# A change to a kernel

A Trainium2 kernel in raw Bass. Each change is traced through the code before it is run; then its result is given, and at the end why.

## The inputs

From the reference program:

~~~python
kernel_name = 'mk_vit_tower_d1_tok_img256_r4_30f2f9'
~~~

The reference program's inputs, by name, type and shape:

~~~text
x: float32 [4, 64, 64, 64]
L0_tok_qkv_w: float32 [192, 64]
L0_tok_qkv_b: float32 [192]
L0_tok_proj_w: float32 [64, 64]
L0_tok_proj_b: float32 [64]
L0_attn_W_dbc: float32 [64, 48]
L0_attn_W_dt: float32 [16, 64]
L0_attn_b_dt: float32 [64]
L0_attn_A_log: float32 [64, 16]
L0_attn_D: float32 [64]
L0_ffn_router_w: float32 [32, 64]
L0_ffn_router_b: float32 [32]
L0_ffn_W1: float32 [32, 64, 16]
L0_ffn_b1: float32 [32, 16]
L0_ffn_W2: float32 [32, 16, 64]
L0_ffn_b2: float32 [32, 64]
~~~

## The kernel

This version passes the check below. Parts that the changes do not touch are left out, as marked.

~~~python
from contextlib import ExitStack
import concourse.bass as bass
from concourse import mybir
F32 = mybir.dt.float32
I32 = mybir.dt.int32
BF16 = mybir.dt.bfloat16
ALU = mybir.AluOpType
ACT = mybir.ActivationFunctionType
AX = mybir.AxisListType
P = 128
C = 64
NH, HD = 8, 8
SIDE = 64
L = SIDE * SIDE
BATCH = 4
HALVES = 2
# ... lines 17 to 19 left out
WIN = 64
NS = 16
RANK = 16
NE, HID = 32, 16
BIG = 1e30
SCALE = float(HD) ** -0.5
LN_EPS = 1e-5
SCAN_EPS = 1e-12
TAIL = 64
BLK = 448
BLOCKS = (L - TAIL) // BLK
SLOW = 2
EXP_ZERO = -104.0
K_IDENT = 0
# ... lines 34 to 44 left out
def vit_layer(nc, x, qkv_w, qkv_b, proj_w, proj_b, w_dbc, w_dt, b_dt, a_log, d_skip,
              router_w, router_b, w1, b1, w2, b2, consts, out):
    ctx = ExitStack()
    with ctx:
        def sb(name, shape, dt=F32):
            return ctx.enter_context(nc.sbuf_tensor(name, shape, dt))
        def sem(name):
            return ctx.enter_context(nc.semaphore(name))
        psum = ctx.enter_context(nc.psum_tensor("psum", [P, 8, 512], F32))
        banks = [psum[:, i, :] for i in range(8)]
        kc = sb("kc", [P, K_END])
        h_all = sb("h_all", [P, SLOTS, C])
        big_a = sb("big_a", [P, HALVES * L])
        big_b = sb("big_b", [P, HALVES * L])
        big_c = sb("big_c", [P, HALVES * L])
        u_all = sb("u_all", [P, HALVES * L])
# ... lines 61 to 63 left out
        bv_col = sb("bv_col", [P, 1])
        wd = sb("wd", [P, RANK + 2 * NS])
        w_delta = sb("w_delta", [P, P])
        b_col = sb("b_col", [P, 1])
        d_col = sb("d_col", [P, 1])
# ... lines 69 to 74 stand in the diff
        with ExitStack() as st1:
            def sb1(name, shape, dt=F32):
                return st1.enter_context(nc.sbuf_tensor(name, shape, dt))
            w_qkv_t = sb1("w_qkv_t", [P, 3 * C])
            wdt = sb1("wdt", [RANK, C])
            wd_t = sb1("wd_t", [RANK, P])
# ... lines 81 to 84 left out
            rot = sb1("rot", [P, 2, 2, 8, 2, 32])
# ... lines 86 to 88 left out
            rbias = sb1("rbias", [P, 2, 8])
            rb_t = sb1("rb_t", [P, 8])
            scan_in, wd_zeroed, a_done = sem("scan_in"), sem("wd_zeroed"), sem("a_done")
            wdt_turned, wdt_copied, wd_done, wd_copied = (
                sem("wdt_turned"), sem("wdt_copied"), sem("wd_done"), sem("wd_copied"))
            kc_in, w_in, bqk_in, row_in = sem("kc_in"), sem("w_in"), sem("bqk_in"), sem("row_in")
# ... lines 95 to 121 stand in the diff
                    dup(sp, a_neg, a_log, scan_in)
                    sp.dma_start(wdt[:, :], w_dt).then_inc(scan_in, 16)
                @block.scalar
                def _(act):
                    for d in range(2):
                        act.dma_start(wraw[:, d, :], qkv_w[0:2 * C, :]).then_inc(w_in, 16)
                        act.dma_start(wraw2[:, d, :], qkv_w[2 * C:3 * C, :]).then_inc(w_in, 16)
                        act.dma_start(praw[:, d, :], proj_w).then_inc(w_in, 16)
# ... lines 130 to 148 stand in the diff
                @block.gpsimd
                def _(pool):
                    for qk in range(2):
                        for eta in range(2):
                            for w in range(2):
                                src = qkv_b[qk * C:qk * C + C].rearrange(
                                    "(h e d o) -> h e d o", e=2, d=4, o=1)[:, eta]
                                p0 = eta * 64 + w * 32
                                pool.dma_start(bqk[p0:p0 + 32, qk:qk + 1], src).then_inc(bqk_in, 16)
                    pool.memset(rot[:, :, :, :, :, :], 0.0).then_inc(zeroed, 1)
# ... lines 159 to 164 left out
                    for qk in range(2):
                        for eta in range(2):
                            def part(src):
                                v = src[:, qk * C:qk * C + C].rearrange("p (h e d) -> p h e d", e=2, d=4)
                                return v[:, :, eta, :].unsqueeze(1).broadcast_to([P, 8, 8, 4])
                            def trig(at):
                                v = kc[:, at:at + 32].rearrange("p (v d) -> p v d", d=4)
                                return v.unsqueeze(2).broadcast_to([P, 8, 8, 4])
                            dst = [rtmp[:, i].rearrange("p v (h d) -> p v h d", d=4) for i in range(2)]
                            pool.tensor_tensor(dst[0], part(w_qkv_t), trig(K_COSR), ALU.mult).then_inc(rot_made, 1)
                            pool.tensor_tensor(dst[1], part(w_swap), trig(K_SINR), ALU.mult).then_inc(rot_made, 1)
                            done += 2
                            pool.wait_ge(rot_made, done)
                            for w in range(2):
                                q = slice(64 * w, 64 * w + 64)
                                i = pool.tensor_tensor(rot[q, qk, eta, :, w, :], rtmp[q, 0], rtmp[q, 1], ALU.add)
# ... lines 181 to 185 left out
                def _(pe):
                    pe.wait_ge(kc_in, 16)
                    pe.wait_ge(w_in, 16 * 6)
                    pe.transpose(banks[2][:, 0:P], wraw[:, :, :], ident)
                    pe.transpose(banks[2][:, P:P + C], wraw2[:, :, :], kc[0:C, 0:C])
                    pe.transpose(banks[2][:, P + C:2 * P], praw[:, :, :], kc[0:C, 0:C]).then_inc(wt_done, 1)
                    pe.wait_ge(bqk_in, 16 * 8)
                    pe.matmul(banks[3][:, 0:2], kc[:, K_SWAP:K_SWAP + P], bqk[:, :],
                              start=True, stop=True).then_inc(wt_done, 1)
# ... lines 195 to 230 stand in the diff
                    dve.wait_ge(wt_done, 1)
                    dve.tensor_copy(w_qkv_t[:, :], banks[2][:, 0:3 * C]).then_inc(wt_copied, 1)
                    for w in range(2):
                        q = slice(64 * w, 64 * w + 64)
                        dve.tensor_copy(w_proj[q, q], banks[2][q, 3 * C:4 * C]).then_inc(wt_copied, 1)
                    dve.wait_ge(wt_copied, 3)
                    for w in range(2):
                        q = slice(64 * w, 64 * w + 64)
# ... lines 239 to 244 left out
                    dve.tensor_copy(bqk_swap[:, :], banks[3][:, 0:2]).then_inc(prep, 1)
                    dve.wait_ge(prep, 3)
                    done = 3
                    for qk in range(2):
                        dve.tensor_scalar(rb_t[:, :], kc[:, K_COSC:K_COSC + 8], bqk[:, qk:qk + 1],
                                          SCALE if qk == 0 else 1.0, ALU.mult, ALU.mult).then_inc(prep, 1)
                        dve.tensor_scalar(rbias[:, qk, :], kc[:, K_SINC:K_SINC + 8], bqk_swap[:, qk:qk + 1],
                                          SCALE if qk == 0 else 1.0, ALU.mult, ALU.mult).then_inc(prep, 1)
                        done += 2
                        dve.wait_ge(prep, done)
                        dve.tensor_tensor(rbias[:, qk, :], rbias[:, qk, :], rb_t[:, :], ALU.add).then_inc(prep, 1)
# ... lines 256 to 273 stand in the diff
                    dve.wait_ge(wd_zeroed, 1)
                    for b in range(2):
                        q = slice(64 * b, 64 * b + 64)
                        dve.tensor_copy(w_delta[q, q], banks[1][q, 0:C]).then_inc(wd_copied, 1)
                    dve.wait_ge(a_done, 1)
                    dve.tensor_scalar(a_neg[:, :], a_neg[:, :], -1.0, None, ALU.mult).then_inc(a_done, 1)
        attention(nc, dict(kc=kc, h_all=h_all, xT=xT, qT=qT, kT=kT, w_v=w_v, w_proj=w_proj,
                           pb_row=pb_row, bv_col=bv_col, banks=banks, u_all=u_all))
        scan_and_experts(nc, dict(kc=kc, psum=psum, h_all=h_all, u=u_all, y=big_b, du=big_a, later=big_c,
                                  spare=(w_v, w_proj), w_delta=w_delta, wd=wd, b_col=b_col, d_col=d_col,
                                  a_neg=a_neg),
                         (router_w, router_b, w1, b1, w2, b2), out)
def attention(nc, t):
    kc, h_all, xT, qT, kT, u_all, banks = (t[n] for n in ("kc", "h_all", "xT", "qT", "kT", "u_all", "banks"))
    w_v, w_proj, pb_row, bv_col = (t[n] for n in ("w_v", "w_proj", "pb_row", "bv_col"))
    ident = kc[:, K_IDENT:K_IDENT + P]
    with ExitStack() as ctx:
        def sb(name, shape, dt=F32):
            return ctx.enter_context(nc.sbuf_tensor(name, shape, dt))
        def sem(name):
            return ctx.enter_context(nc.semaphore(name))
        q_st = sb("q_st", [P, 4, 2, WIN])
        k_st = sb("k_st", [P, 4, NH, WIN])
        x_st = sb("x_st", [P, 4, 2, WIN])
# ... lines 298 to 312 left out
        xh = sb("xh", [P, 4, C])
# ... lines 314 to 335 left out
        with nc.Block() as block:
            @block.sync
            def _(sp):
                def body(i):
                    if not first(i):
                        sp.wait_ge(v_done, i)
                    for d in range(2):
                        for k in range(2):
                            sp.dma_start(x_st[:, 2 * k:2 * k + 2, d, :], slot_pair(xT, i, k)).then_inc(x_staged, 16)
# ... lines 345 to 348 left out
            def _(pool):
# ... lines 350 to 353 left out
                def mask_q(i, k):
# ... lines 355 to 357 left out
                    pool.tensor_tensor(q_st[:, 2 * k:2 * k + 2], q, of_window, ALU.mult).then_inc(q_masked, 1)
                def mask_k(i, s):
# ... lines 360 to 362 left out
                    pool.tensor_tensor(k_st[:, s], k, mask, ALU.mult).then_inc(k_masked, 1)
                def body(i):
# ... lines 365 to 368 left out
                    if live(i, 4):
                        pool.wait_ge(xc_done, i - 3)
                        pool.tensor_tensor(sq[:, :, :], xc[:, :, :], xc[:, :, :], ALU.mult).then_inc(sq_done, 1)
# ... lines 372 to 387 left out
            def _(pe):
# ... lines 389 to 415 left out
                def body(i):
# ... lines 417 to 469 left out
            def _(act):
# ... lines 471 to 476 left out
                def copy_t(i, s):
# ... lines 478 to 480 left out
                    act.activation(prob_t[:, s % 2, :], banks[2 + s % 2][:, :], ACT.Copy).then_inc(prob_t_done, 1)
                def copy_v(i, hf):
# ... lines 483 to 485 left out
                    for e in range(2):
                        q = slice(64 * e, 64 * e + 64)
                        src = banks[6][q, hf * 256:hf * 256 + 256].rearrange(
                            "p (sw n e d) -> p sw n e d", n=4, e=2, d=HD)[:, :, :, e, :]
                        dst = v_st[q, 2 * hf:2 * hf + 2, :, :, e, 0:HD].rearrange("p s w n d -> p (s w) n d")
                        a = act.activation(dst, src, ACT.Copy)
                    a.then_inc(v_copied, 1)
                def body(i):
# ... lines 494 to 511 left out
                    if live(i, 4):
                        act.wait_ge(u_turned, i - 3)
                        j = i - 4
                        at = j // 2 * 512 + j % 2 * 32
# ... lines 516 to 526 left out
            def _(dve):
                ones = v_st[:, :, :, :, :, HD]
# ... lines 529 to 562 left out
                def body(i):
                    if live(i, 0):
                        lower(i, 0)
                    if live(i, 3):
                        h = h_all[:, bass.ds(i * 4 - 12, 4), :]
                        dve.tensor_reduce(nsum[:, :], h, AX.X, ALU.add, negate=True).then_inc(nsum_done, 1)
# ... lines 569 to 571 left out
                        dve.scalar_tensor_tensor(xc[:, :, :], nsum[:, :].unsqueeze(2).broadcast_to([P, 4, C]),
                                                 1.0 / C, h, ALU.mult, ALU.add).then_inc(xc_done, 1)
# ... lines 574 to 579 left out
                    if live(i, 3):
                        dve.wait_ge(sq_done, i - 2)
                        dve.tensor_reduce(ssum[:, :], sq[:, :, :], AX.X, ALU.add).then_inc(ssum_done, 1)
# ... lines 583 to 599 left out
    return bass.AP(tensor=a.tensor, offset=a.offset, ap=[list(a.ap[0]), [L // 2, 2], [1, WIN]],
                   dep_tracking_offset=a.dep_tracking_offset)
def raster(arr, at):
    a = arr[:, bass.ds(at, 7 * SIDE + 32)]
    return bass.AP(tensor=a.tensor, offset=a.offset, ap=[list(a.ap[0]), [16, 2], [SIDE, 8], [1, 16]],
                   dep_tracking_offset=a.dep_tracking_offset)
def scan_and_experts(nc, t, moe, out):
    with ExitStack() as ctx:
        def sb(name, shape, dt=F32):
            return ctx.enter_context(nc.sbuf_tensor(name, shape, dt))
# ... lines 610 to 620 left out
def selective_scan(nc, ctx, t, moe):
# ... lines 622 to 624 left out
    kc, psum, u, y, du, later, w_delta, wd, b_col, d_col, a_neg = (
        t[n] for n in ("kc", "psum", "u", "y", "du", "later", "w_delta", "wd", "b_col", "d_col", "a_neg"))
    def sb(name, shape, dt=F32):
        return ctx.enter_context(nc.sbuf_tensor(name, shape, dt))
    def sem(name):
# ... lines 630 to 635 stand in the diff
    alive = sb("alive", [P, 2 * NS])
    alive_n = sb("alive_n", [1, 2 * NS + 1], I32)
    carry = sb("carry", [P, HALVES, NS])
    bufs = sb("bufs", [P, 3, 4 * BLK])
    buf_a, buf_b, buf_c = (bufs[:, i, :] for i in range(3))
# ... lines 641 to 646 stand in the diff
    rmin_done, alive_done, count_done, flag_done = sem("rmin_done"), sem("alive_done"), sem("count_done"), sem("flag_done")
    tail_cum, tail_ln, tail_rec, eps_set = sem("tail_cum"), sem("tail_ln"), sem("tail_rec"), sem("eps_set")
    u_tail, later_tail, du_tail, y_tail = (
        buf[:, :].rearrange("p (a t) -> p a t", a=2)[:, :, L - TAIL:L] for buf in (u, later, du, y))
    moe_in, rw_turned, b2_split = sem("moe_in"), sem("rw_turned"), sem("b2_split")
    with nc.Block() as block:
        @block.sync
        def _(sp):
            for d in range(2):
                sp.dma_start(rw[:, d, :], router_w).then_inc(moe_in, 16)
            sp.dma_start(rb_row[:, :], router_b.partition_broadcast(P)).then_inc(moe_in, 16)
            for g in range(4):
                sp.dma_start(b1c[:, g:g + 1], b1[8 * g:8 * g + 8, :].rearrange("e (h o) -> (e h) o", o=1)
                             ).then_inc(moe_in, 16)
            for j in range(3):
                sp.dma_start(b2r[32 * j:32 * j + 32, :], b2).then_inc(moe_in, 16)
            for d in range(2):
                sp.dma_start(w1x[64 * d:64 * d + 64, :, :], w1.rearrange("e d h -> d e h")).then_inc(moe_in, 16)
            sp.dma_start(w2x[:, :, :], w2.rearrange("(g e) h d -> (e h) g d", g=4)).then_inc(moe_in, 16)
            sp.wait_ge(moe_in, 16 * 13)
        @block.tensor
        def _(pe):
            for n in range(CH):
                if n >= 2:
                    pe.wait_ge(z_read, n - 1)
                for k in range(2):
                    m = pe.matmul(psum[:, n % 2 * 2 + k, :], w_delta[:, :],
                                  u[:, n * STEP + k * 512:n * STEP + k * 512 + 512], start=True, stop=True)
                m.then_inc(z_done, 1)
            pe.wait_ge(const_set, 1)
            pe.wait_ge(moe_in, 16 * 13)
            pe.transpose(psum[:, 6, 0:NE], rw[:, :, :], kc[0:NE, 0:NE]).then_inc(rw_turned, 1)
            pe.wait_ge(alive_done, 2)
            pe.matmul(psum[0:1, 7, 0:2 * NS], ones[:, :], alive[:, :], start=True, stop=True).then_inc(count_done, 1)
        @block.vector
        def _(dve):
            def later_sum(half):
# ... lines 684 to 692 stand in the diff
                m = slice(n * STEP, n * STEP + STEP)
                dve.tensor_scalar(du[:, m], z, b_col[:, 0:1], 0.0, ALU.add, ALU.max).then_inc(pos_done, 1)
                dve.wait_ge(pos_done, n + 1)
                if n >= 2:
                    dve.wait_ge(e_done, n - 1)
                dve.scalar_tensor_tensor(mag[:, n % 2, :], du[:, m], -2.0, z, ALU.mult, ALU.add).then_inc(z_read, 1)
            dve.wait_ge(rw_turned, 1)
            dve.tensor_copy(rwx[:, :], psum[:, 6, 0:NE])
# ... lines 701 to 703 left out
            for m, last in enumerate((L - TAIL - BLK - 1, L - TAIL - 1)):
                dve.tensor_tensor(rmin[:, m:m + 1], later[:, last:last + 1], later[:, L + last:L + last + 1],
                                  ALU.min).then_inc(rmin_done, 1)
            dve.wait_ge(rmin_done, 2)
# ... lines 708 to 717 stand in the diff
                              ).then_inc(flag_done, 1)
        @block.scalar
        def _(act):
            for n in range(CH):
                act.wait_ge(z_read, n + 1)
                m = slice(n * STEP, n * STEP + STEP)
# ... lines 724 to 730 stand in the diff
            act.wait_ge(z_read, CH)
            for n in range(NS):
                e = act.activation(tail_a[:, n * P:n * P + P].rearrange("p (a t) -> p a t", a=2), later_tail,
                                   ACT.Exp, scale=a_neg[:, n:n + 1])
# ... lines 735 to 737 left out
            act.activation(tail_b[:, :], tail_a[:, :], ACT.Ln, bias=eps[:, 0:1]).then_inc(tail_ln, 1)
            act.wait_ge(tail_ln, 1)
            act.activation(tail_b[:, :], tail_b[:, :], ACT.Exp, scale=-1.0).then_inc(tail_rec, 1)
        @block.gpsimd
        def _(pool):
            pool.memset(ones[:, :], 1.0).then_inc(const_set, 1)
            pool.memset(eps[:, :], SCAN_EPS).then_inc(eps_set, 1)
            pool.memset(carry[:, :, :], 0.0)
            for n in range(CH):
                pool.wait_ge(ln_done, n + 1)
                m = slice(n * STEP, n * STEP + STEP)
                pool.tensor_tensor(du[:, m], du[:, m], later[:, m], ALU.add).then_inc(delta_done, 1)
                if (n + 1) % (CH // 2) == 0:
                    pool.wait_ge(delta_done, n + 1)
                    pool.memset(later[:, n * STEP + STEP - 1:n * STEP + STEP], 0.0).then_inc(last_set, 1)
# ... lines 753 to 756 left out
            for j in range(1, 3):
                for k in range(j, 3):
                    q = slice(32 * k, 32 * k + 32)
                    pool.tensor_tensor(b2r[q, :], b2r[q, :], b2p[q, :], ALU.subtract).then_inc(b2_split, 1)
                    done += 1
                    pool.wait_ge(b2_split, done)
                    pool.tensor_copy(b2p[q, :], b2r[q, :]).then_inc(b2_split, 1)
# ... lines 764 to 775 stand in the diff
    w_b, w_c = t["spare"]
    w_rep = later[:, 0:L].rearrange("p (n d) -> p n d", d=P)
    a_n = sb("a_n", [P, 1])
    state = sb("state", [P, HALVES])
    CR = 2
    credited = (c_done, rec_done, term_done, ratio_done, out_done, y_added)
    def two(buf, r):
        return buf[:, r * 2 * BLK:(r + 1) * 2 * BLK].rearrange("p (a t) -> p a t", a=2)
    def block_of(arr, blk):
        if isinstance(blk, int):
            return arr[:, :].rearrange("p (a t) -> p a t", a=2)[:, :, blk * BLK:blk * BLK + BLK]
        return arr[:, :].rearrange("p (a t) -> p a t", a=2)[:, :, bass.ds(blk * BLK, BLK)]
    def states(eng, mine, last, start, far, near, end, between):
        credit = CR if last in credited else 0
        for s in mine:
            if s in credited:
                eng.sem_inc(s, CR)
        def skip(q, n):
            if not (isinstance(q, int) and credit + q == 0):
                eng.wait_ge(last, q + credit)
            for s in mine:
                eng.sem_inc(s, n)
        def some(lo, hi):
            with eng.Fori(lo, hi) as n:
                is_near = eng.value_load(alive_n[0:1, bass.ds(n + NS, 1)], min_val=0, max_val=P)
                start(n)
                is_far = eng.value_load(alive_n[0:1, bass.ds(n, 1)], min_val=0, max_val=P)
                with eng.If(is_far > 0):
                    far(n * BLOCKS)
                with eng.Else():
                    skip(n * BLOCKS, BLOCKS - 1)
                with eng.If(is_near > 0):
                    near(n * BLOCKS)
                with eng.Else():
                    skip(n * BLOCKS + (BLOCKS - 1), 1)
                end(n)
        some(0, SLOW)
        between()
        rest = eng.value_load(alive_n[0:1, 2 * NS:2 * NS + 1], min_val=0, max_val=P)
        with eng.If(rest > 0):
            some(SLOW, NS)
        with eng.Else():
            skip(SLOW * BLOCKS, (NS - SLOW) * BLOCKS)
    def nothing(*_):
        pass
    def far_near(eng, body):
        def far(q0):
            with eng.Fori(0, (BLOCKS - 1) // 2) as pair:
                for r in range(2):
                    body(q0 + pair * 2 + r, pair * 2 + r, r)
        def near(q0):
            body(q0 + (BLOCKS - 1), BLOCKS - 1, 0)
        return far, near
    with nc.Block() as block:
        @block.gpsimd
        def _(pool):
            def duc(q, blk, r):
                pool.wait_ge(lnc_done, q + 1)
                pool.tensor_tensor(two(buf_a, r), two(buf_a, r), block_of(du, blk), ALU.mult).then_inc(duc_done, 1)
            def add(q, blk, r):
                pool.wait_ge(out_done, q + (CR + 1))
                pool.tensor_tensor(block_of(y, blk), block_of(y, blk), two(buf_c, r), ALU.add).then_inc(y_added, 1)
            def start(n):
                pool.wait_ge(c_done, n * BLOCKS + CR)
                pool.wait_ge(rec_done, n * BLOCKS + CR)
                pool.wait_ge(out_done, n * BLOCKS + CR)
                pool.wait_ge(y_added, n * BLOCKS + CR)
                pool.tensor_copy(a_n[:, :], a_neg[:, bass.ds(n, 1)]).then_inc(rep_staged, 1)
                pool.wait_ge(rep_staged, n * 5 + 1)
                for w, at in ((w_b, RANK), (w_c, RANK + NS)):
                    for b in range(2):
                        q = slice(64 * b, 64 * b + 64)
                        pool.tensor_copy(w[q, q], wd[q, bass.ds(n + at, 1)].to_broadcast([64, 64])
                                         ).then_inc(rep_staged, 1)
                pool.wait_ge(rep_staged, n * 5 + 5)
            def far(q0):
                duc(q0, 0, 0)
                with pool.Fori(0, (BLOCKS - 1) // 2 - 1) as pair:
                    for r in range(2):
                        duc(q0 + pair * 2 + (r + 1), pair * 2 + (r + 1), 1 - r)
                        add(q0 + pair * 2 + r, pair * 2 + r, r)
                m = BLOCKS - 2
                duc(q0 + m, m, m % 2)
                add(q0 + (m - 1), m - 1, (m - 1) % 2)
                add(q0 + m, m, m % 2)
            def near(q0):
                duc(q0 + (BLOCKS - 1), BLOCKS - 1, 0)
                add(q0 + (BLOCKS - 1), BLOCKS - 1, 0)
            states(pool, (duc_done, y_added), y_added, start, far, near, nothing, nothing)
        @block.tensor
        def _(pe):
            def body(q, blk, r):
                for k, w, used, done in ((0, w_b, term_done, b_done), (2, w_c, out_done, c_done)):
                    pe.wait_ge(used, q + (CR - 1))
                    for half in range(HALVES):
# ... lines 871 to 876 stand in the diff
            pe.wait_ge(rep_made, 4)
            pe.wait_ge(out_done, NS * BLOCKS + CR)
            for n in range(2 * NS):
                m = pe.matmul(psum[:, n // 4, n % 4 * P:n % 4 * P + P], w_rep[:, n, :], u_tail,
# ... lines 881 to 884 left out
        def _(act):
            def body(q, blk, r):
                act.wait_ge(ratio_done, q + (CR - 1))
                act.activation(two(buf_a, r), block_of(later, blk), ACT.Exp, scale=a_n[:, 0:1]).then_inc(cum_done, 1)
                act.wait_ge(cum_done, q + 1)
# ... lines 890 to 898 stand in the diff
                               ).then_inc(rep_made, 1)
                act.activation(w_rep[q, :, other], ones[q, :].unsqueeze(2).to_broadcast([64, 2 * NS, 64]), ACT.Copy,
                               scale=0.0).then_inc(rep_made, 1)
        @block.vector
        def _(dve):
            def body(q, blk, r):
                dve.wait_ge(b_done, q + 1)
                dve.wait_ge(duc_done, q + 1)
                a, c = two(buf_a, r), two(buf_c, r)
# ... lines 908 to 936 stand in the diff
                k = slice(m * 1024, m * 1024 + 1024)
                dve.wait_ge(tail_bc, m + 1)
                dve.tensor_tensor(tail_a[:, k], tail_a[:, k], psum[:, 2 * m:2 * m + 2, :].rearrange("p b n -> p (b n)"),
                                  ALU.mult).then_inc(tail_term, 1)
            dve.wait_ge(tail_term, 2)
            dve.tensor_tensor(all_n[:, :, :, 0], all_n[:, :, :, 0], carry[:, :, :].rearrange("p a n -> p n a"),
                              ALU.add).then_inc(tail_term, 1)
            dve.wait_ge(tail_term, 3)
            sums = bufs[:, :, :].rearrange("p a n -> p (a n)")[:, 0:NS * P]
            for m in range(4):
                s = dve.tensor_tensor_scan(sums[:, m * 512:m * 512 + 512], kc[:, K_SEG:K_SEG + 512],
                                           tail_a[:, m * 512:m * 512 + 512], 0.0, ALU.mult, ALU.add)
                s.then_inc(tail_sum, 1)
            dve.wait_ge(tail_rec, 1)
            for m in range(2):
                k = slice(m * 1024, m * 1024 + 1024)
                dve.wait_ge(tail_sum, 2 * m + 2)
                dve.tensor_tensor(sums[:, k], sums[:, k], tail_b[:, k], ALU.mult).then_inc(tail_sum, 4)
            for m in range(2):
                k = slice(m * 1024, m * 1024 + 1024)
                dve.wait_ge(tail_sum, 12)
                dve.wait_ge(tail_bc, m + 3)
                dve.tensor_tensor(sums[:, k], sums[:, k], psum[:, 4 + 2 * m:6 + 2 * m, :].rearrange("p b n -> p (b n)"),
                                  ALU.mult).then_inc(tail_out, 1)
# ... lines 961 to 966 left out
def backwards(arr, at, n):
    ap = arr[:, at + n - 1:at + n]
    return bass.AP(tensor=ap.tensor, offset=ap.offset, ap=[list(ap.ap[0]), [-1, n]])
def store_quad(eng, out, src, i, done):
    at = i // 2 * 512 + i % 2 * 32 + i // 16 * L
    flat = out.rearrange("b t d -> (b t) d")
    for k in range(2):
        for b2 in range(2):
            a = flat[bass.ds(at + (k * 16 + b2 * L), 1), :]
            dst = bass.AP(tensor=a.tensor, offset=a.offset, ap=[[SIDE * C, 8], [C, 16], [1, C]],
                          dep_tracking_offset=a.dep_tracking_offset)
            eng.dma_start(dst, src[:, 2 * k + b2, :]).then_inc(done, 16)
def experts(nc, ctx, t, out):
    kc, psum, y, h_all, w1x, w2x, b1c, b2p, rwx, rb_row = (
        t[n] for n in ("kc", "psum", "y", "h_all", "w1x", "w2x", "b1c", "b2p", "rwx", "rb_row"))
    ident = kc[:, K_IDENT:K_IDENT + P]
    def sb(name, shape, dt=F32):
        return ctx.enter_context(nc.sbuf_tensor(name, shape, dt))
    def sem(name):
        return ctx.enter_context(nc.semaphore(name))
# ... lines 987 to 997 left out
    xh = sb("m_xh", [P, 4, C])
# ... lines 999 to 1012 left out
    x_turned, x_copied, logits_done, lg_done = sem("m_x_turned"), sem("m_x_copied"), sem("logits_done"), sem("lg_done")
# ... lines 1014 to 1034 left out
    with nc.Block() as block:
        @block.sync
        def _(sp):
            with sp.Fori(0, QUADS) as i:
                sp.wait_ge(out_made, i + 1)
                store_quad(sp, out, out_st[:, :, :], i, stored)
            sp.wait_ge(stored, QUADS * 64)
        @block.gpsimd
        def _(pool):
            pool.memset(mhalf[:, :], -0.5).then_inc(power_set, 1)
            pool.tensor_copy(ident_b[:, :], ident).then_inc(masks_set, 1)
            pool.tensor_scalar(off[:, :, :], kc[:, K_EYE:K_EYE + NE].unsqueeze(2).to_broadcast([P, NE, HID]),
                               1.0, BIG, ALU.subtract, ALU.mult).then_inc(masks_set, 1)
            pool.wait_ge(power_set, 1)
            def body(i):
# ... lines 1050 to 1052 left out
                pool.tensor_tensor(sq[:, :, :], xc[:, :, :], xc[:, :, :], ALU.mult).then_inc(sq_done, 1)
# ... lines 1054 to 1056 left out
                if not first(i):
                    pool.wait_ge(x_turned, i)
                pool.tensor_tensor(xh[:, :, :], xc[:, :, :], rstd[:, :].unsqueeze(2).broadcast_to([P, 4, C]),
                                   ALU.mult).then_inc(xh_done, 1)
            steps(pool, body)
        @block.tensor
        def _(pe):
# ... lines 1064 to 1074 left out
            def body(i):
# ... lines 1076 to 1079 left out
                if live(i, 1):
# ... lines 1081 to 1085 left out
                    m.then_inc(x_turned, 1)
# ... lines 1087 to 1108 left out
                if live(i, 2):
# ... lines 1110 to 1114 left out
                    for g in range(4):
# ... lines 1116 to 1119 left out
                        for b in range(2):
                            m = pe.matmul(psum[64 * b:64 * b + 64, 6, 0:256], w2x[:, g, :],
# ... lines 1122 to 1125 left out
                if live(i, 1):
# ... lines 1127 to 1129 left out
                    for s in range(4):
                        m = pe.matmul(psum[0:96, LOGIT_BANK[s % 2], s // 2 * P:s // 2 * P + P],
                                      mark[:, s, :, :].rearrange("p j e -> p (j e)"), ident_b[:, :],
                                      start=True, stop=True, skip_group_check=True)
                    m.then_inc(mark_turned, 1)
                    pe.wait_ge(x_half, i * 4)
                    for g, b in X_PARTS[4:]:
                        x_part(g, b, False)
# ... lines 1138 to 1144 stand in the diff
            def body(i):
                if live(i, 0):
                    if not first(i):
                        act.wait_ge(y_turned, i)
                    act.activation(y_st[:, :, :].rearrange("p k (r x) -> p k r x", r=8),
                                   raster(y, i // 2 * 512 + i % 2 * 32), ACT.Copy).then_inc(y_staged, 1)
# ... lines 1151 to 1164 stand in the diff
                    act.activation(o_t[:, :, :].rearrange("p k t -> p (k t)"), psum[:, 6, 0:256], ACT.Copy
                                   ).then_inc(o_copied, 1)
                if live(i, 1):
                    act.wait_ge(mark_turned, i)
                    act.activation(mark_t[:, :, :], psum[0:96, 1:3, 0:256], ACT.Copy).then_inc(mark_copied, 1)
            steps(act, body)
        @block.vector
        def _(dve):
            def body(i):
                if live(i, 2):
# ... lines 1175 to 1177 left out
                    dve.tensor_scalar(hid[:, 2, :], psum[:, HID_BANK[2], :], b1c[:, 2:3], 0.0, ALU.add, ALU.max
                                      ).then_inc(relu_dve, 1)
                if live(i, 0):
                    h = h_all[:, bass.ds(i * 4, 4), :]
                    dve.wait_ge(y_turned, i + 1)
                    dve.tensor_tensor(h, h, psum[:, 0, 0:256].rearrange("p (s d) -> p s d", s=4), ALU.add
# ... lines 1184 to 1186 left out
                    dve.tensor_reduce(nsum[:, :], h, AX.X, ALU.add, negate=True).then_inc(nsum_done, 1)
# ... lines 1188 to 1190 left out
                    dve.scalar_tensor_tensor(xc[:, :, :], nsum[:, :].unsqueeze(2).broadcast_to([P, 4, C]),
                                             1.0 / C, h, ALU.mult, ALU.add).then_inc(xc_done, 1)
# ... lines 1193 to 1203 left out
                if live(i, 0):
                    dve.wait_ge(sq_done, i + 1)
                    dve.tensor_reduce(ssum[:, :], sq[:, :, :], AX.X, ALU.add).then_inc(ssum_done, 1)
# ... lines 1207 to 1276 left out
~~~

## The check

Each version is built for the chip and then run in the instruction-level simulator with its race detector on. The run must end, and the outputs must be finite and agree with the reference within bounds. A version can fail by a data race, a semaphore race, a deadlock, NaN or inf, wrong values, a read of memory that it has not written, or a refusal by the build. The simulator fills memory that was never written with NaN and refuses most reads of bytes that still belong to an earlier tile. The race detector takes semaphore waits and drains, with what follows from them, as order. Queue order serves between TensorE's matmuls and transposes, except in the row-tile case below; on another engine it does not order a compute instruction's write after an earlier compute instruction's read, whatever the distance. It also counts as data races, when nothing orders them, two engines on one PSUM bank and 32-partition quadrant, reads included; two matmuls from different row tiles of one tiling mode into one bank and quadrant; and two Pool instructions in which different Q7 cores both read or both write the same 16 partitions, the cores being counted from each operand's start partition. A wait on an engine's compute instruction covers its earlier compute instructions. Most reads of SBUF or PSUM bytes last written under another tensor's name are refused, padding included.

## Change 1, to the kernel above

~~~diff
--- before.py
+++ after.py
@@ -69,6 +69,7 @@
         a_neg = sb("a_neg", [P, NS])
         ident = kc[:, K_IDENT:K_IDENT + P]
         xT, qT, kT = big_a, big_b, big_c
+        xT_cols = u_all
         def dup(eng, dst, src, s):
             for half in range(2):
                 eng.dma_start(dst[64 * half:64 * half + 64], src).then_inc(s, 16)
@@ -95,27 +96,38 @@
             x_in = [sem(f"x_in{s}") for s in range(CHUNKS)]
             zeroed, wt_done, wt_copied = sem("zeroed"), sem("wt_done"), sem("wt_copied")
             prep, bias_ready, rot_ready = sem("prep"), sem("bias_ready"), sem("rot_ready")
-            x_turned, x_left, x_right = sem("x_turned"), sem("x_left"), sem("x_right")
+            x_turned, x_even, x_odd = sem("x_turned"), sem("x_even"), sem("x_odd")
             rot_made = sem("rot_made")
-            qk_done, q_left, q_right = sem("qk_done"), sem("q_left"), sem("q_right")
+            qk_done, qk_act, qk_dve = sem("qk_done"), sem("qk_act"), sem("qk_dve")
             xin = h_all[:, :, :]
-            def copy_x(eng, op, n, w, *kind):
+            def copy_x(eng, op, n, *kind):
                 rho, j, c4 = n // 8, n // 2 % 4, n % 2
-                eng.wait_ge(x_turned, 2 * n + w + 1)
-                at = j * WIN + rho * 8 + c4 * 4
-                a = xT[64 * w:64 * w + 64, at:at + 1]
-                dst = bass.AP(tensor=a.tensor, offset=a.offset,
-                              ap=[list(a.ap[0]), [1, 4], [4 * WIN, 32], [16, 4]])
-                bank = banks[4 * w + n % 4]
-                return op(dst, bank[0:64, :].rearrange("p (c a b) -> p c a b", c=4, a=32), *kind)
+                eng.wait_ge(x_turned, n + 1)
+                bank = banks[4 + n % 4][:, :].rearrange("p (c a b) -> p c a b", c=4, a=32)
+                for arr, r_step, c_step in ((xT, 8, 1), (xT_cols, 1, 8)):
+                    at = j * WIN + rho * r_step + c4 * 4 * c_step
+                    a = arr[:, at:at + 1]
+                    dst = bass.AP(tensor=a.tensor, offset=a.offset,
+                                  ap=[list(a.ap[0]), [c_step, 4], [4 * WIN, 32], [2 * r_step, 4]])
+                    i = op(dst, bank, *kind)
+                return i
+            def copy_qk(eng, m, eta):
+                half, qk, v = m // 16, m // 8 % 2, m % 8
+                q = slice(64 * eta, 64 * eta + 64)
+                dst = (qT, kT)[qk][q, half * L:half * L + L].rearrange("p (s r c) -> p s r c", r=8, c=8)
+                dst = dst[:, :, :, v] if eta else dst[:, :, v, :]
+                eng.wait_ge(qk_done, m + 1)
+                src = banks[4 + m % 4][q, :].rearrange("p (s c) -> p s c", c=8)
+                return dst, src, rbias[q, qk, v:v + 1], SCALE if qk == 0 else 1.0
             with nc.Block() as block:
                 @block.sync
                 def _(sp):
                     sp.dma_start(kc[:, :], consts).then_inc(kc_in, 16)
                     rows = x.rearrange("b (a z) col d -> (b a) (z col) d", z=2)
                     for ch in range(CHUNKS):
-                        sp.dma_start(xin[:, ch * 16:ch * 16 + 16, :], rows[:, ch * 16:ch * 16 + 16, :]
-                                     ).then_inc(x_in[ch], 16)
+                        for w in range(2):
+                            sp.dma_start(xin[:, ch * 16 + w:ch * 16 + 16:2, :],
+                                         rows[:, ch * 16 + w * 8:ch * 16 + w * 8 + 8, :]).then_inc(x_in[ch], 16)
                     dup(sp, wd, w_dbc, scan_in)
                     dup(sp, b_col, b_dt.rearrange("(d o) -> d o", o=1), scan_in)
                     dup(sp, d_col, d_skip.rearrange("(d o) -> d o", o=1), scan_in)
@@ -130,19 +142,12 @@
                     act.dma_start(pb_row[:, :], proj_b.partition_broadcast(P)).then_inc(row_in, 16)
                     dup(act, bv_col, qkv_b[2 * C:3 * C].rearrange("(d o) -> d o", o=1), row_in)
                     act.preload_act_table_set("natural_log_exp_and_others")
-                    for n in range(16):
-                        copy_x(act, act.activation, n, 0, ACT.Copy).then_inc(x_left, 1)
-                    for half in range(2):
-                        if half == 0:
-                            act.wait_ge(bias_ready, 1)
-                        for n in range(16):
-                            qk, v = n // 8, n % 8
-                            dst = (qT, kT)[qk][0:64, half * L:half * L + L].rearrange(
-                                "p (s r c) -> p s r c", r=8, c=8)[:, :, v, :]
-                            act.wait_ge(qk_done, half * 16 + n + 1)
-                            act.activation(dst, banks[4 + n % 4][0:64, :].rearrange("p (s c) -> p s c", c=8),
-                                           ACT.Identity, bias=rbias[0:64, qk, v:v + 1],
-                                           scale=SCALE if qk == 0 else 1.0).then_inc(q_left, 1)
+                    for n in range(0, 16, 2):
+                        copy_x(act, act.activation, n, ACT.Copy).then_inc(x_even, 1)
+                    act.wait_ge(bias_ready, 1)
+                    for m in range(32):
+                        dst, psum_in, bias, scale = copy_qk(act, m, m % 2)
+                        act.activation(dst, psum_in, ACT.Identity, bias=bias, scale=scale).then_inc(qk_act, 1)
                     act.wait_ge(scan_in, 16 * 9)
                     act.activation(a_neg[:, :], a_neg[:, :], ACT.Exp).then_inc(a_done, 1)
                     act.wait_ge(row_in, 48)
@@ -195,36 +200,36 @@
                     pe.wait_ge(prep, 3)
                     for n in range(16):
                         rho, j, c4 = n // 8, n // 2 % 4, n % 2
-                        pe.wait_ge(x_in[rho * 4 + j], 16)
-                        for w in range(2):
-                            if n >= 4:
-                                pe.wait_ge((x_left, x_right)[w], n - 3)
-                            for c in range(4):
-                                t0 = rho * SIDE + j * 16 + w * 8 + c4 * 4 + c
-                                t = pe.transpose(banks[4 * w + n % 4][0:64, c * P:c * P + P], xin[:, t0, :], ident)
-                            t.then_inc(x_turned, 1)
-                    pe.wait_ge(x_left, 16)
-                    pe.wait_ge(x_right, 16)
-                    pe.wait_ge(scan_in, 16 * 9)
-                    pe.transpose(banks[0][0:RANK, 0:P], wd[:, 0:RANK], ident).then_inc(wdt_turned, 1)
+                        pe.wait_ge(x_in[rho * 4 + j], 32)
+                        if n >= 4:
+                            pe.wait_ge((x_even, x_odd)[n % 2], n // 2 - 1)
+                        for c in range(4):
+                            t0 = rho * SIDE + j * 16 + c4 * 8 + c * 2
+                            t = pe.transpose(banks[4 + n % 4][:, c * P:c * P + P], xin[:, t0:t0 + 2, :], ident)
+                        t.then_inc(x_turned, 1)
+                    pe.wait_ge(x_even, 8)
+                    pe.wait_ge(x_odd, 8)
                     for half in range(2):
                         if half == 1:
-                            pe.wait_ge(wdt_copied, 1)
-                            pe.matmul(banks[1][:, 0:C], wd_t[:, :], wdt[:, :], start=True, stop=True
-                                      ).then_inc(wd_done, 1)
+                            pe.wait_ge(scan_in, 16 * 9)
+                            pe.transpose(banks[0][0:RANK, 0:P], wd[:, 0:RANK], ident).then_inc(wdt_turned, 1)
                         pe.wait_ge(rot_ready, 4)
-                        xh = xT[:, half * L:half * L + L].rearrange("p (s r c) -> p s r c", r=8, c=8)
+                        by_row, by_col = (arr[:, half * L:half * L + L].rearrange("p (s v n) -> p s v n", v=8, n=8)
+                                          for arr in (xT, xT_cols))
                         for n in range(16):
                             qk, v = n // 8, n % 8
                             m = half * 16 + n
                             if m >= 4:
-                                pe.wait_ge(q_left, m - 3)
-                                pe.wait_ge(q_right, m - 3)
+                                pe.wait_ge(qk_act, m - 3)
+                                pe.wait_ge(qk_dve, m - 3)
                             bank = banks[4 + n % 4]
-                            pe.matmul(bank[0:64, :], rot[:, qk, 0, v], xh[:, :, v, :],
+                            pe.matmul(bank[0:64, :], rot[:, qk, 0, v], by_row[:, :, v, :],
                                       start=True, stop=True)
-                            pe.matmul(bank[64:128, :], rot[:, qk, 1, v], xh[:, :, :, v],
+                            pe.matmul(bank[64:128, :], rot[:, qk, 1, v], by_col[:, :, v, :],
                                       start=True, stop=True).then_inc(qk_done, 1)
+                    pe.wait_ge(wdt_copied, 1)
+                    pe.matmul(banks[1][:, 0:C], wd_t[:, :], wdt[:, :], start=True, stop=True
+                              ).then_inc(wd_done, 1)
                 @block.vector
                 def _(dve):
                     dve.wait_ge(zeroed, 3)
@@ -256,18 +261,12 @@
                         done += 1
                         dve.wait_ge(prep, done)
                     dve.sem_inc(bias_ready, 1)
-                    for n in range(16):
-                        copy_x(dve, dve.tensor_copy, n, 1).then_inc(x_right, 1)
-                    for half in range(2):
-                        for n in range(16):
-                            qk, v = n // 8, n % 8
-                            dst = (qT, kT)[qk][64:128, half * L:half * L + L].rearrange(
-                                "p (s r c) -> p s r c", r=8, c=8)[:, :, :, v]
-                            dve.wait_ge(qk_done, half * 16 + n + 1)
-                            src = banks[4 + n % 4][64:128, :].rearrange("p (s c) -> p s c", c=8)
-                            dve.tensor_scalar(dst, src, SCALE if qk == 0 else 1.0, rbias[64:128, qk, v:v + 1],
-                                              ALU.mult, ALU.add).then_inc(q_right, 1)
-                        if half == 0:
+                    for n in range(1, 16, 2):
+                        copy_x(dve, dve.tensor_copy, n).then_inc(x_odd, 1)
+                    for m in range(32):
+                        dst, psum_in, bias, scale = copy_qk(dve, m, 1 - m % 2)
+                        dve.tensor_scalar(dst, psum_in, scale, bias, ALU.mult, ALU.add).then_inc(qk_dve, 1)
+                        if m == 15:
                             dve.wait_ge(wdt_turned, 1)
                             dve.tensor_copy(wd_t[:, :], banks[0][0:RANK, 0:P]).then_inc(wdt_copied, 1)
                     dve.wait_ge(wd_done, 1)
@@ -630,6 +629,7 @@
         return ctx.enter_context(nc.semaphore(name))
     STEP = 1024
     CH = HALVES * L // STEP
+    POOL_DU = L // 2
     ones = sb("ones", [P, 1])
     eps = sb("eps", [P, 1])
     rmin = sb("rmin", [P, 2])
@@ -641,6 +641,7 @@
     tail_a = sb("tail_a", [P, NS * P])
     tail_b = sb("tail_b", [P, NS * P])
     mag = tail_a[:, :].rearrange("p (a b) -> p a b", a=2)
+    unit_set = sem("unit_set")
     const_set, pos_done, z_done, z_read = sem("const_set"), sem("pos_done"), sem("z_done"), sem("z_read")
     e_done, ln_done, delta_done, scan_done = sem("e_done"), sem("ln_done"), sem("delta_done"), sem("scan_done")
     last_set, y_set, du_done = sem("last_set"), sem("y_set"), sem("du_done")
@@ -684,9 +685,10 @@
                 dve.wait_ge(delta_done, (half + 1) * CH // 2)
                 dve.wait_ge(last_set, half + 1)
                 at = half * L
-                dve.tensor_tensor_scan(backwards(later, at, L - 1), ones[:, 0:1].to_broadcast([P, L - 1]),
+                dve.tensor_tensor_scan(backwards(later, at, L - 1), psum[:, 4, 0:1].to_broadcast([P, L - 1]),
                                        backwards(du, at + 1, L - 1), 0.0, ALU.mult, ALU.add).then_inc(scan_done, 1)
-            dve.wait_ge(const_set, 1)
+            dve.memset(psum[:, 4, 0:1], 1.0).then_inc(unit_set, 1)
+            dve.wait_ge(unit_set, 1)
             for n in range(CH):
                 dve.wait_ge(z_done, n + 1)
                 z = psum[:, n % 2 * 2:n % 2 * 2 + 2, :].rearrange("p b n -> p (b n)")
@@ -708,10 +710,8 @@
             for m in range(2):
                 dve.tensor_scalar(alive[:, m * NS:m * NS + NS], a_neg[:, :], rmin[:, m:m + 1], EXP_ZERO,
                                   ALU.mult, ALU.is_gt).then_inc(alive_done, 1)
-            at = L
-            dve.tensor_tensor(du[:, at:at + L], du[:, at:at + L], u[:, at:at + L], ALU.mult).then_inc(du_done, 1)
-            m = slice(3 * 2048, 4 * 2048)
-            dve.tensor_scalar(y[:, m], u[:, m], d_col[:, 0:1], None, ALU.mult).then_inc(y_set, 1)
+            m = slice(POOL_DU, 2 * L)
+            dve.tensor_tensor(du[:, m], du[:, m], u[:, m], ALU.mult).then_inc(du_done, 1)
             dve.wait_ge(count_done, 1)
             dve.tensor_copy(alive_n[:, 0:2 * NS], psum[0:1, 7, 0:2 * NS]).then_inc(flag_done, 1)
             dve.tensor_reduce(alive_n[:, 2 * NS:2 * NS + 1], psum[0:1, 7, NS + SLOW:2 * NS], AX.X, ALU.max
@@ -724,7 +724,7 @@
                 act.activation(later[:, m], mag[:, n % 2, :], ACT.Exp, bias=b_col[:, 0:1]).then_inc(e_done, 1)
                 act.wait_ge(e_done, n + 1)
                 act.activation(later[:, m], later[:, m], ACT.Ln, bias=1.0).then_inc(ln_done, 1)
-            for n in range(3):
+            for n in range(4):
                 m = slice(n * 2048, n * 2048 + 2048)
                 act.activation(y[:, m], u[:, m], ACT.Copy, scale=d_col[:, 0:1]).then_inc(y_set, 1)
             act.wait_ge(scan_done, 2)
@@ -764,12 +764,14 @@
                     done += 1
                     pool.wait_ge(b2_split, done)
             pool.wait_ge(scan_done, 1)
-            pool.tensor_tensor(du[:, 0:L], du[:, 0:L], u[:, 0:L], ALU.mult).then_inc(du_done, 1)
+            m = slice(0, POOL_DU)
+            pool.tensor_tensor(du[:, m], du[:, m], u[:, m], ALU.mult).then_inc(du_done, 1)
     rep_staged, b_done, c_done, cum_done, lnc_done, rec_done = (
         sem("rep_staged"), sem("b_done"), sem("c_done"), sem("cum_done"), sem("lnc_done"), sem("rec_done"))
     duc_done, term_done, sum_done, ratio_done, out_done, y_added, state_set, state_kept = (
         sem("duc_done"), sem("term_done"), sem("sum_done"), sem("ratio_done"), sem("out_done"),
         sem("y_added"), sem("state_set"), sem("state_kept"))
+    units_set = sem("units_set")
     rep_made, tail_du, tail_bc, tail_term, tail_sum, tail_out = (
         sem("rep_made"), sem("tail_du"), sem("tail_bc"), sem("tail_term"),
         sem("tail_sum"), sem("tail_out"))
@@ -871,6 +873,7 @@
                         m = pe.matmul(psum[:, 4 * r + k + half, 0:BLK], w[:, :],
                                       u[:, bass.ds(half * L + blk * BLK, BLK)], start=True, stop=True)
                     m.then_inc(done, 1)
+            pe.wait_ge(units_set, 2)
             def start(n):
                 pe.wait_ge(rep_staged, n * 5 + 5)
             states(pe, (b_done, c_done), c_done, start, *far_near(pe, body), nothing, nothing)
@@ -890,9 +893,11 @@
                 act.activation(two(buf_b, r), two(buf_a, r), ACT.Ln, bias=eps[:, 0:1]).then_inc(lnc_done, 1)
                 act.wait_ge(lnc_done, q + 1)
                 act.activation(two(buf_b, r), two(buf_b, r), ACT.Exp, scale=-1.0).then_inc(rec_done, 1)
+                act.wait_ge(sum_done, q + 1)
+                act.activation(state[:, :], two(buf_c, r)[:, :, BLK - 1], ACT.Copy).then_inc(state_set, 1)
             def start(n):
                 act.wait_ge(rep_staged, n * 5 + 1)
-            states(act, (cum_done, lnc_done, rec_done), rec_done, start, *far_near(act, body), nothing, nothing)
+            states(act, (cum_done, lnc_done, rec_done, state_set), rec_done, start, *far_near(act, body), nothing, nothing)
             for b in range(2):
                 q, other = slice(64 * b, 64 * b + 64), slice(64 - 64 * b, 128 - 64 * b)
                 act.activation(w_rep[q, :, q], wd[q, RANK:].unsqueeze(2).to_broadcast([64, 2 * NS, 64]), ACT.Copy
@@ -908,29 +913,32 @@
                 dve.tensor_tensor(a, a, psum[:, 4 * r:4 * r + 2, 0:BLK], ALU.mult).then_inc(term_done, 1)
                 dve.wait_ge(term_done, q + (CR + 1))
                 dve.wait_ge(y_added, q + (CR - 1))
+                dve.wait_ge(c_done, q + (CR + 1))
                 for half in range(HALVES):
-                    m = dve.tensor_tensor_scan(c[:, half, :], ones[:, 0:1].to_broadcast([P, BLK]), a[:, half, :],
+                    m = dve.tensor_tensor_scan(c[:, half, :], psum[:, 4 * r + 2, 511:512].to_broadcast([P, BLK]), a[:, half, :],
                                                state[:, half:half + 1], ALU.mult, ALU.add)
                 m.then_inc(sum_done, 1)
                 dve.wait_ge(sum_done, q + 1)
-                dve.tensor_copy(state[:, :], c[:, :, BLK - 1]).then_inc(state_set, 1)
                 dve.wait_ge(rec_done, q + (CR + 1))
                 dve.wait_ge(state_set, q + 1)
                 dve.tensor_tensor(c, c, two(buf_b, r), ALU.mult).then_inc(ratio_done, 1)
                 dve.wait_ge(ratio_done, q + (CR + 1))
-                dve.wait_ge(c_done, q + (CR + 1))
                 dve.tensor_tensor(c, c, psum[:, 4 * r + 2:4 * r + 4, 0:BLK], ALU.mult).then_inc(out_done, 1)
+            for r in range(2):
+                dve.memset(psum[:, 4 * r + 2, 511:512], 1.0).then_inc(units_set, 1)
+            dve.wait_ge(units_set, 2)
             def start(n):
                 dve.memset(state[:, :], 0.0).then_inc(state_kept, 1)
                 dve.wait_ge(state_kept, n * 2 + 1)
             def end(n):
+                dve.wait_ge(state_set, n * BLOCKS + BLOCKS)
                 dve.tensor_copy(carry[:, :, bass.ds(n, 1)], state[:, :].unsqueeze(2)).then_inc(state_kept, 1)
                 dve.wait_ge(state_kept, n * 2 + 2)
             all_n = tail_a[:, :].rearrange("p (n a t) -> p n a t", n=NS, a=2)
             def between():
                 dve.tensor_tensor(all_n, all_n, du_tail.unsqueeze(1).broadcast_to([P, NS, 2, TAIL]), ALU.mult
                                   ).then_inc(tail_du, 1)
-            states(dve, (term_done, sum_done, state_set, ratio_done, out_done), out_done,
+            states(dve, (term_done, sum_done, ratio_done, out_done), out_done,
                    start, *far_near(dve, body), end, between)
             dve.wait_ge(tail_du, 1)
             for m in range(2):
@@ -1138,7 +1146,7 @@
             steps(pe, body)
         @block.scalar
         def _(act):
-            def relu(i, n, g):
+            def relu(i, g):
                 act.wait_ge(hid_done, i * 4 + (g - 7))
                 act.activation(hid[:, g, :], psum[:, HID_BANK[g], :], ACT.Relu, bias=b1c[:, g:g + 1]
                                ).then_inc(relu_act, 1)
@@ -1151,14 +1159,14 @@
                 if live(i, 2):
                     if not first(i, 2):
                         act.wait_ge(o_done, i * 2 - 4)
-                    relu(i, 0, 0)
-                    relu(i, 1, 1)
+                    relu(i, 0)
                 if live(i, 1):
                     act.wait_ge(x_turned, i)
                     act.activation(x_t[:, :, :].rearrange("p k t -> p (k t)"), psum[:, 1, 0:256], ACT.Copy
                                    ).then_inc(x_copied, 1)
                 if live(i, 2):
-                    relu(i, 2, 3)
+                    relu(i, 1)
+                    relu(i, 3)
                     act.wait_ge(o_done, i * 2 - 2)
                     if not first(i, 2):
                         act.wait_ge(o_turned, i - 2)
~~~

### Trace

1. Hunks in order.
- Prologue: `xT_cols = u_all`; `x_even/x_odd` replace `x_left/x_right`, and `qk_act/qk_dve` replace `q_left/q_right`. `copy_x` drains a whole bank into two arrays; `copy_qk` alternates engines by `m % 2`.
- SP: 16 strided x loads, two per `x_in[ch]`.
- PE: 128-column transposes into banks 4 to 7; `wd` transpose and `wd_done` matmul moved.
- Scan block 1: the ones operand becomes `psum[:, 4, 0:1]` under `unit_set`; du product split at `POOL_DU`; ACT makes all four y pieces.
- Scan block 2: the state copy moves from DVE to ACT, so `state_set` joins ACT's `mine`; ones in column 511 of banks 2 and 6 under `units_set`; DVE's `c_done` wait moves earlier; `end` waits on `state_set`.
- Experts: `relu` order against the `x_t` copy.

2. x loads. Chunk slot `16ch + 2k + w` takes source `16ch + 8w + k`. PE reads `t0 = rho*64 + j*16 + c4*8 + 2c`, which is k = 4*c4 + c with both w, giving output partitions 64w + channel. Each `x_in` receives 32 and PE waits for 32, the full count of both DMAs. That is consistent.

3. Bank reuse under transposes. n=4 waits `x_even >= 1` (copy of n=0), n=5 waits `x_odd >= 1` (n=1), and n=15 waits `x_odd >= 6` (n=11). Each copy's increment rides on its second drain, which covers the first. The waits for 8 and 8 precede the projections, so banks 4 to 7 are free and both x arrays are written.

4. `copy_qk`. At even m ACT takes partitions 0 to 63 and DVE 64 to 127; odd m swaps them. Both engines read different quadrants of one bank, which the Trainium skill's PSUM page measures as clean. m=4 waits `qk_act >= 1` and `qk_dve >= 1`; m=31 waits 28. ACT reads `rbias` after `bias_ready`, raised after the last `prep` wait. `by_col` with v selects column v across n, matching `dst[:, :, :, v]`.

5. Could moving `wdt_turned` close a cycle? DVE waits for it after m=15. PE issues that transpose after m=15's matmuls, which of DVE's copies need only `qk_dve >= 12`. `wdt_copied` is then waited for after m=31. There is no cycle.

6. `u_all` as scratch: attention writes it only in the next block, under the same tensor name. The projections' reads have ended, since `qk_done` is consumed by both engines.

7. Block 1's unit value. PE there uses banks 0 to 3, 6 and 7, so bank 4 is DVE's alone; the memset is fp32 and waited for. The scan has one PSUM tensor input, within the rule of at most one. For du, Pool takes 0 to L/2 after `scan_done >= 1`; DVE takes the remainder after `rmin_done >= 2`. The scan wait before the `rmin` inputs falls in lines left out, but a wait on `rmin_done` covers the earlier DVE scans.

8. Column 511. Matmuls write `0:BLK`, 448 columns, so 511 survives; `first_mm` clears bits and not data. PE waits `units_set >= 2` first. DVE's scan now reads bank 4r+2, also the target of the c matmul of q. The line `dve.wait_ge(c_done, q + (CR + 1))` precedes it, and PE's q+2 write waits `out_done >= q+3`, which is out(q). So within one state the bank is not shared in time. The earlier wait cannot hang, since c(q) needs nothing that DVE makes later than out(q-1).

9. State in the running body. ACT: rec(q), wait `sum_done >= q+1`, copy, `state_set`. DVE: scan(q), wait `state_set >= q+1`, then overwrite c. The next scan reads state after that wait, and ACT's write follows the scan's completion. Bodies agree.

10. State under `skip`. ACT's call is `states(act, (cum_done, lnc_done, rec_done, state_set), rec_done, ...)`. `skip` does `eng.wait_ge(last, q + credit)` and then `eng.sem_inc(s, n)` for each s. Formerly rec was ACT's last instruction of a body; now the state copy follows it. Can the bare increment pass the copy in flight?

11. Inside `some`: near(n-1) then a skipped far(n). Before the skip, ACT's `start(n)` waits `rep_staged >= 5n+1`, which Pool raises after `out_done >= n*BLOCKS + CR`, that is out of q = n*BLOCKS-1. DVE made that after its `state_set` wait. So the copy has landed and this place is closed. A far run followed by a skipped near would be open, but `later` falls toward the tail, so a state alive far is alive near too.

12. After `some(0, SLOW)`: `between()` is `nothing` on ACT, then `rest` is loaded, and on zero `skip(SLOW * BLOCKS, (NS - SLOW) * BLOCKS)` runs with no `start`. BLOCKS = 4032/448 = 9, so q = 18: wait `rec_done >= 20`, then `state_set += 126`. rec(17) has landed before the state copy of q=17 even issues, because that copy waits `sum_done >= 18`, after `rec_done`. So the wait holds nothing back.

13. The copy of q=17 is an engine instruction; `sem_inc` is a sequencer one. The skill's PSUM page says sequencer instructions wait only for dispatch of earlier ones. So `state_set` can go from 17 to 143 while the copy is in flight. DVE's waits `state_set >= 18`, both before `ratio` and in `end(1)`, can be met by that increment, leaving `carry` and the overwrite of c unordered with the copy. Other engines' `last` is still their final increment: DVE `out_done`, Pool `y_added`, PE `c_done`.

14. Does this path run? It needs near(1) alive and `rest` zero. SLOW = 2 is laid out for the first two states lasting and the others dying; the input values are not printed. If near(1) is also skipped, step 11's staging leaves nothing in flight.

15. Remaining: relu order 0, 1, 3 is kept, so `relu_act` counts hold; the PE side of `hid_done` and `x_turned` is left out.

16. Weighing: the prologue and PSUM ones close on their waits. The one open place is ACT's final `skip`, whose guard names `rec_done` while `state_set` is raised later. The likely report is a semaphore race on `state_set`; a data race on `state` or `buf_c` comes from the same gap. A pass would need the input to avoid that path.

Verdict before the run: it fails with a semaphore race (chance of passing: 27 in 100).

### Result

The version failed with a semaphore race.

~~~text
SemaphoreRace: Activation (I-3118) increments semaphore 197:state_set from 18 to 144 and is not ordered after DVE (I-3252)'s wait for it >= 18, which can be met by Activation (I-2963) (incremented it to 18) and also by this update: on hardware the wait may pass after either.
~~~

## Trying a fix

Steps 12 and 13 found it: ACT's closing `skip` (I-3118) raises `state_set` from 18 to 144 without waiting for the copy I-2963, whose 18 DVE's I-3252 needs. ACT must complete each copy before leaving its body, which also covers both skips inside `some`.

~~~diff
--- before.py
+++ after.py
@@ -896,4 +896,5 @@
                 act.wait_ge(sum_done, q + 1)
                 act.activation(state[:, :], two(buf_c, r)[:, :, BLK - 1], ACT.Copy).then_inc(state_set, 1)
+                act.wait_ge(state_set, q + 1)
             def start(n):
                 act.wait_ge(rep_staged, n * 5 + 1)
~~~

After q = 17 ACT waits for `state_set >= 18`, so the increment of 126 follows the one DVE counts. The copy needs only `sum_done` of its own q, which DVE raises without waiting for that copy, so no cycle is added; all counts stay, and `rec_done` keeps its credit. The remaining risk is a fault that this race hid, likely in the reordered expert block, whose matching PE lines are left out. Chance of passing: 83 in 100.

The patched version passed the check.

The run confirms that waiting for each copy in ACT's body orders the 126; the check passed, and the patched version was not run on a chip. It cures the fault and keeps the change. ACT's next body can no longer issue before the copy ends, though only a following skip needs that; `skip`'s guard could be mended instead. "The copy needs only `sum_done`" is too narrow: ACT's waits for `ratio_done`, `cum_done` and `lnc_done` precede it. The forecast's second fault was a guess at left-out PE lines.

## Why change 1 failed

By the check's rule, an increment that a wait did not count is safe if ordered after the wait or after the increments that the wait counted. Before the change, rec was the last increment of ACT's body, so the guard `rec_done` covered the whole list. `state_set` was DVE's, whose guard `out_done` came after its state copy.

On a chip the sequencer waits only for dispatch of earlier instructions, as the Trainium skill's PSUM page states. The increment could therefore overtake the copy, and DVE could store an old `state` into `carry` or overwrite `c` under the read (not run).

The trace in hindsight. The forecast was right. Steps 12 and 13 decided it: the guard `rec_done >= 20`, the 126 added, and DVE's waits for 18 in the body and in `end(1)`.

One reason is false. Step 12 says that rec(17) has landed before the copy of q = 17 issues, because the copy waits for `sum_done >= 18`. DVE's scan raises `sum_done` without a wait for `rec_done` of that q, which DVE waits for only afterwards, so that wait does not show that rec has landed. The wait may therefore still hold the `skip` back until rec(17) ends, but what step 13 needs stands: `rec_done >= 20` does not cover the copy in either case. Step 13's "from 17 to 143" is the overtaking order on a chip, 17 + 126, so it is no error in the count.

The result settles step 14's doubt: the path with `rest` zero ran. Step 7 leaned on left-out lines, and step 11's claim that a far-only state cannot occur rests on `later` falling toward the tail. The patched version does not depend on that claim, since its wait stands in every body that runs.

To carry over. When a semaphore joins a list that a skip path bumps with bare increments, check that each bump is ordered after the earlier increments of that semaphore that a wait counts, or after that wait itself, including after the final loop where no start wait follows. A guard that names the engine's last increment of the body gives that order where the body's increments are on compute instructions, and so does a wait inside the body, as in the patch.
